# A change to a kernel

A Trainium2 kernel in Tile for eight cores. Each change is traced through the code before it is run; then its result is given, and at the end why.

## The inputs

From the reference program:

~~~python
kernel_name = 'mk_xattn_ffn_d2_seqx_r2_778531'
~~~

The reference program's inputs, by name, type and shape, before any split over the cores:

~~~text
x: bfloat16 [8, 512, 512]
ctx_768: bfloat16 [8, 512, 384]
L0_xattn_Wv: bfloat16 [256, 512]
L0_xattn_bv: bfloat16 [256]
L0_xattn_Wt: bfloat16 [256, 384]
L0_xattn_bt: bfloat16 [256]
L0_ffn_w1: bfloat16 [2048, 512]
L0_ffn_conv_w: bfloat16 [2048, 1, 3]
L0_ffn_conv_b: bfloat16 [2048]
L0_ffn_w2: bfloat16 [512, 2048]
L1_xattn_w_q: bfloat16 [512, 512]
L1_xattn_b_q: bfloat16 [512]
L1_xattn_w_k: bfloat16 [384, 512]
L1_xattn_b_k: bfloat16 [512]
L1_xattn_w_v: bfloat16 [384, 512]
L1_xattn_b_v: bfloat16 [512]
L1_xattn_w_o: bfloat16 [512, 512]
L1_xattn_b_o: bfloat16 [512]
L1_ffn_W_r: bfloat16 [512, 512]
L1_ffn_W_k: bfloat16 [512, 512]
L1_ffn_W_v: bfloat16 [512, 512]
L1_ffn_mu_r: bfloat16 [512]
L1_ffn_mu_k: bfloat16 [512]
~~~

## The kernel

This version passes the check below.

~~~python
from contextlib import ExitStack
from concourse import mybir
from concourse.masks import make_identity
F32 = mybir.dt.float32
BF16 = mybir.dt.bfloat16
U16 = mybir.dt.uint16
FP16 = mybir.dt.float16
ALU = mybir.AluOpType
ACT = mybir.ActivationFunctionType
AX = mybir.AxisListType
P = 128
GROUPS = [list(range(8))]
MAGIC = 12582912.0
EIGHT = ("core_a", "core_b", "hbm")
def input_shard_spec():
    return {
        "x": (EIGHT, None, None),
        "ctx_768": (EIGHT, None, None),
        "L0_ffn_w1": (EIGHT, None),
        "L0_ffn_w2": (None, EIGHT),
        "L1_ffn_W_r": (EIGHT, None),
        "L1_ffn_W_k": (EIGHT, None),
        "L1_ffn_W_v": (EIGHT, None),
    }
def kernel(tc, ins, outs):
    nc = tc.nc
    V, S, G, T = nc.vector, nc.scalar, nc.gpsimd, nc.tensor
    out = outs[0]
    with (
        tc.sbuf_pool(name="const", bufs=1) as cp,
        tc.sbuf_pool(name="work", bufs=2) as wp,
        tc.psum_pool(name="ps", bufs=1) as pp,
        ExitStack() as stack,
    ):
        def c(name, shape, dt=BF16):
            return cp.tile(shape, dt, name=name, tag=name)
        def w(name, shape, dt=BF16, bufs=2):
            return wp.tile(shape, dt, name=name, tag=name, bufs=bufs)
        def ca(name, shape, tag, dt=BF16):
            return cp.tile(shape, dt, name=name, tag=tag)
        def f512(name="f512"):
            return wp.tile([P, 512], F32, name=name, tag="f512", bufs=6)
        def one(shape, dt=F32):
            return pp.tile(shape, dt, name="one", tag="one", bufs=8)
        def send(cc, k, dst, src):
            return cc.remote_dma_broadcast_einops(dst, src, remote_sem=cc.sems[k], repeat="R p f -> S p R f")
        x_sb = ca("x_sb", [P, 4, 512], "x_sb")
        xr_ = ins["x"][0].rearrange("(i p) d -> p i d", p=P)
        nc.sync.dma_start(out=x_sb[:, 0:2, :], in_=xr_[:, 0:2, :])
        ctx = c("ctx", [P, 4, 384])
        nc.scalar.dma_start(out=ctx[:], in_=ins["ctx_768"][0].rearrange("(i p) d -> p i d", p=P))
        nc.sync.dma_start(out=x_sb[:, 2:4, :], in_=xr_[:, 2:4, :])
        Wt = c("Wt", [P, 2, 384])
        nc.scalar.dma_start(out=Wt[:], in_=ins["L0_xattn_Wt"][:, :].rearrange("(a p) d -> p a d", p=P))
        Wv = ca("Wv", [P, 2, 512], "Wv")
        nc.sync.dma_start(out=Wv[:], in_=ins["L0_xattn_Wv"][:, :].rearrange("(a p) d -> p a d", p=P))
        pro = ca("pro", [P, 4, 1024], "pro")
        w1s = pro[:, 0].rearrange("p (a d) -> p a d", a=2)
        nc.scalar.dma_start(out=w1s, in_=ins["L0_ffn_w1"][:, :].rearrange("(a p) d -> p a d", p=P))
        w2s = pro[:, 1].rearrange("p (a d) -> p a d", a=4)
        nc.sync.dma_start(out=w2s, in_=ins["L0_ffn_w2"][:, :].rearrange("(a p) h -> p a h", p=P))
        vecs0 = c("vecs0", [4, P])
        nc.gpsimd.dma_start(out=vecs0[0:2, :], in_=ins["L0_xattn_bv"][:].rearrange("(a p) -> a p", p=P))
        nc.gpsimd.dma_start(out=vecs0[2:4, :], in_=ins["L0_xattn_bt"][:].rearrange("(a p) -> a p", p=P))
        wrk = c("wrk", [P, 512])
        nc.scalar.dma_start(out=wrk[0:64, :], in_=ins["L1_ffn_W_r"][:, :])
        nc.sync.dma_start(out=wrk[64:128, :], in_=ins["L1_ffn_W_k"][:, :])
        wvv = c("wvv", [64, 512])
        nc.sync.dma_start(out=wvv[:], in_=ins["L1_ffn_W_v"][:, :])
        cw = c("cw", [16, 384])
        nc.sync.dma_start(out=cw[:], in_=ins["L0_ffn_conv_w"][:, :, :].rearrange("(a p) o j -> a (p o j)", p=P))
        wk = c("wk", [P, 3, 512])
        nc.sync.dma_start(out=wk[:], in_=ins["L1_xattn_w_k"][:, :].rearrange("(a p) d -> p a d", p=P))
        NV = 36
        vo = {}
        vecs = c("vecs", [NV, P])
        r0 = 0
        for nm, n in (("L0_ffn_conv_b", 16), ("L1_xattn_b_k", 4), ("L1_xattn_b_q", 4),
                      ("L1_xattn_b_v", 4), ("L1_ffn_mu_r", 4), ("L1_ffn_mu_k", 4)):
            nc.sync.dma_start(out=vecs[r0:r0 + n, :], in_=ins[nm][:].rearrange("(a p) -> a p", p=P))
            vo[nm] = r0
            r0 += n
        wvx = c("wvx", [P, 3, 512])
        nc.sync.dma_start(out=wvx[:], in_=ins["L1_xattn_w_v"][:, :].rearrange("(a p) d -> p a d", p=P))
        wq = c("wq", [P, 4, 512])
        nc.sync.dma_start(out=wq[:], in_=ins["L1_xattn_w_q"][:, :].rearrange("(a p) d -> p a d", p=P))
        wo = c("wo", [P, 4, 512])
        nc.sync.dma_start(out=wo[:], in_=ins["L1_xattn_w_o"][:, :].rearrange("(a p) d -> p a d", p=P))
        bo = c("bo", [P, 512])
        nc.sync.dma_start(out=bo[:], in_=ins["L1_xattn_b_o"][:].unsqueeze(0).to_broadcast([P, 512]))
        ident = c("ident", [P, P])
        make_identity(nc, ident[:])
        onesf = c("onesf", [P, P], F32)
        V.memset(onesf[:], 1.0)
        ones = c("ones", [P, P])
        V.memset(ones[:], 1.0)
        nhalf = c("nhalf", [P, 4], F32)
        G.memset(nhalf[:], -0.5)
        x3T = c("x3T", [P, 4, 514])
        G.memset(x3T[:, :, 0:2], 0.0)
        hsb = [c(f"hs{k}", [P, 2, 514]) for k in range(2)]
        for k in range(2):
            G.memset(hsb[k][:, :, 0:1], 0.0)
            G.memset(hsb[k][:, :, 513:514], 0.0)
        def col(nm, i):
            return vcol[:, vo[nm] + i:vo[nm] + i + 1]
        w12T = cp.tile([P, 16, 1024], BF16, name="w12T", tag="w12T")
        w1T = w12T[:, 0:8, :]
        w2T = w12T[:, 8:16, :]
        wffT = c("wffT", [P, 8, 768])
        totg = c("totg", [16, 8, 2], F32)
        wcc = stack.enter_context(tc.collective(replica_groups=GROUPS, shared_outs=[totg[:], w1T, w2T, wffT[:]], sems=4))
        def ev(eng, dst, src):
            if eng is S:
                S.copy(out=dst, in_=src)
            else:
                V.tensor_copy(dst, src)
        def normed(srcs):
            n = len(srcs)
            mv = w("mv", [P, 2, 2], F32, 6)
            for k, s in enumerate(srcs):
                st = w("bnst", [P, 6], F32, 4)
                V.bn_stats(out=st[:], in_=s)
                V.bn_aggr(out=mv[:, k, :], in_=st[:])
            rstd = w("rstd", [P, 2, 2], F32, 6)
            G.tensor_scalar(out=rstd[:, 1, 0:n], in0=mv[:, 0:n, 1], scalar1=1e-5, scalar2=None, op0=ALU.add)
            G.tensor_tensor(out=rstd[:, 0, 0:n], in0=rstd[:, 1, 0:n], in1=nhalf[:, 0:n], op=ALU.pow)
            xns = []
            for k, s in enumerate(srcs):
                xn = w("xn", [P, 512], BF16, 4)
                V.tensor_scalar(out=xn[:], in0=s, scalar1=mv[:, k, 0:1], scalar2=rstd[:, 0, k:k + 1], op0=ALU.subtract, op1=ALU.mult)
                xns.append(xn)
            return xns
        def flip(dst, srcs, nk, eng):
            n = len(srcs)
            ps = one([P, nk, n, P], BF16)
            for i, s in enumerate(srcs):
                for kt in range(nk):
                    T.transpose(ps[:, kt, i, :], s[:, kt * P:(kt + 1) * P], ident[:])
            ev(eng, dst, ps[:].rearrange("p k n f -> p k (n f)"))
        ctxT = c("ctxT", [P, 3, 512])
        xT = ca("xT", [P, 4, 512], "xT")
        WtT = ca("WtT", [P, 3, 256], "WtT")
        WvT = ca("WvT", [P, 4, 256], "WvT")
        pabs = c("pabs", [P, 2], F32)
        xn01 = normed([x_sb[:, i, :] for i in (0, 1)])
        xn23 = normed([x_sb[:, i, :] for i in (2, 3)])
        for k in range(2):
            junk = w("ta", [P, 1024], BF16, 3)
            S.activation(junk[:], pro[:, k], ACT.Abs, accum_out=pabs[:, k:k + 1])
        flip(ctxT[:, :, 0:256], [ctx[:, i, :] for i in (0, 1)], 3, V)
        flip(xT[:, :, 0:256], xn01, 4, S)
        flip(ctxT[:, :, 256:512], [ctx[:, i, :] for i in (2, 3)], 3, V)
        vps = one([P, 4], BF16)
        T.transpose(vps[:], vecs0[:], ident[0:4, 0:4])
        bvt = c("bvt", [P, 4], F32)
        V.tensor_copy(bvt[:], vps[:])
        flip(WtT[:], [Wt[:, a, :] for a in range(2)], 3, V)
        flip(xT[:, :, 256:512], xn23, 4, S)
        flip(WvT[:], [Wv[:, a, :] for a in range(2)], 4, V)
        ps = one([P, 2])
        T.matmul(ps[0:16, :], lhsT=onesf[:, 0:16], rhs=pabs[:], start=True, stop=True)
        tot = c("tot", [16, 2], F32)
        V.tensor_copy(tot[:], ps[0:16, :])
        inc0 = send(wcc, 3, totg[:], tot[:])
        wcc.wait_inc(wcc.sems[3], inc0, acquire=[totg[:]])
        w1raw = pro[:, 2]
        w2raw = pro[:, 3]
        ps = one([P, 4, 2, P], BF16)
        for kt in range(4):
            for a in range(2):
                T.transpose(ps[:, kt, a, :], w1s[:, a, kt * P:(kt + 1) * P], ident[:])
        S.copy(out=w1raw, in_=ps[:].rearrange("p k a f -> p (k a f)"))
        def project(dst, b0, wT, src, nk):
            y2 = w("ta", [P, 2, 512], BF16, 3)
            for m in range(2):
                ps = one([P, 512])
                for kt in range(nk):
                    T.matmul(ps[:], lhsT=wT[:, kt, m * P:(m + 1) * P], rhs=src[:, kt, :], start=kt == 0, stop=kt == nk - 1)
                bias = bvt[:, b0 + m:b0 + m + 1]
                V.tensor_scalar(out=dst[:, m, :], in0=ps[:], scalar1=bias, scalar2=None, op0=ALU.add)
                S.activation(y2[:, m, :], ps[:], ACT.Square, bias=bias)
            return y2
        def inv_norm(nm, y2):
            ps = one([P, 4])
            for i in range(4):
                for m in range(2):
                    T.matmul(ps[:, i:i + 1], lhsT=y2[:, m, i * P:(i + 1) * P], rhs=ones[:, 0:1], start=m == 0, stop=m == 1)
            ss = c(nm + "s", [P, 4], F32)
            V.tensor_scalar(out=ss[:], in0=ps[:], scalar1=1e-30, scalar2=None, op0=ALU.max)
            r = c(nm + "r", [P, 4], F32)
            G.tensor_tensor(out=r[:], in0=ss[:], in1=nhalf[:], op=ALU.pow)
            return ss, r
        tT = c("tT", [P, 2, 512])
        vT = c("vT", [P, 2, 512])
        t2 = project(tT, 2, WtT, ctxT, 3)
        v2 = project(vT, 0, WvT, xT, 4)
        ts_, rt = inv_norm("t", t2)
        vs_, rv = inv_norm("v", v2)
        rtp = one([P, 512])
        for i in range(4):
            dg = w("dgf", [P, P], F32, 4)
            V.tensor_scalar(out=dg[:], in0=ident[:], scalar1=rt[:, i:i + 1], scalar2=None, op0=ALU.mult)
            T.matmul(rtp[:, i * P:(i + 1) * P], lhsT=onesf[:], rhs=dg[:], start=True, stop=True)
        rts_ = ca("rts", [P, 512], "Wv", F32)
        S.copy(out=rts_[:], in_=rtp[:])
        si = c("si", [P, 4], F32)
        V.scalar_tensor_tensor(out=si[:], in0=vs_[:], scalar=1e8, in1=rv[:], op0=ALU.mult, op1=ALU.mult)
        tsum = c("tsum", [1, 2], F32)
        V.tensor_reduce(out=tsum[:], in_=totg[0:1].rearrange("p r f -> p f r"), axis=AX.X, op=ALU.add)
        ps = one([P, 2])
        T.matmul(ps[:], lhsT=onesf[0:1, :], rhs=tsum[:], start=True, stop=True)
        th = c("th", [P, 2], F32)
        V.tensor_scalar(out=th[:], in0=ps[:], scalar1=0.5 / (2048 * 512), scalar2=0.5e-5, op0=ALU.mult, op1=ALU.max)
        nth = c("nth", [P, 2], F32)
        V.tensor_scalar(out=nth[:], in0=th[:], scalar1=-1.0, scalar2=None, op0=ALU.mult)
        mean = c("mean", [P, 2], F32)
        V.tensor_scalar(out=mean[:], in0=th[:], scalar1=2.0, scalar2=None, op0=ALU.mult)
        def ternary(k, flat):
            ta = w("ta", [P, 1024], BF16, 3)
            tb = w("ta", [P, 1024], BF16, 3)
            V.tensor_scalar(out=ta[:], in0=flat, scalar1=th[:, k:k + 1], scalar2=None, op0=ALU.is_gt)
            V.tensor_scalar(out=tb[:], in0=flat, scalar1=nth[:, k:k + 1], scalar2=None, op0=ALU.is_lt)
            t = pro[:, k]
            V.tensor_tensor(out=t, in0=ta[:], in1=tb[:], op=ALU.subtract)
            return t
        inc1 = send(wcc, 0, w1T, ternary(0, w1raw))
        x1 = c("x1", [P, 4, 512], F32)
        xqT = ca("xqT", [P, 4, 512], "xqT")
        sm = c("sm", [P, 4, 8], F32)
        psds = []
        for i in range(4):
            ps = one([P, 512])
            for m in range(2):
                T.matmul(ps[:], lhsT=vT[:, m, i * P:(i + 1) * P], rhs=tT[:, m, :], start=m == 0, stop=m == 1)
            psds.append(ps)
        ds = []
        for i in range(4):
            A = f512()
            V.scalar_tensor_tensor(out=A[:], in0=rts_[:], scalar=si[:, i:i + 1], in1=psds[i][:], op0=ALU.min, op1=ALU.mult)
            V.scalar_tensor_tensor(out=x1[:, i, :], in0=A[:], scalar=rv[:, i:i + 1], in1=x_sb[:, i, :], op0=ALU.mult, op1=ALU.add, accum_out=sm[:, i, 0:1])
            V.tensor_scalar(out=sm[:, i, 1:2], in0=sm[:, i, 0:1], scalar1=-1.0 / 512, scalar2=None, op0=ALU.mult)
            d = f512()
            ds.append(d)
            S.activation(d[:], x1[:, i, :], ACT.Identity, bias=sm[:, i, 1:2])
            jk = w("jk", [P, 512])
            S.activation(jk[:], d[:], ACT.Square, accum_out=sm[:, i, 2:3])
            if i % 2 == 1:
                pr = slice(i - 1, i + 1)
                G.tensor_scalar(out=sm[:, pr, 3], in0=sm[:, pr, 2], scalar1=1.0 / 512, scalar2=1e-5, op0=ALU.mult, op1=ALU.add)
                G.tensor_tensor(out=sm[:, pr, 3], in0=sm[:, pr, 3], in1=nhalf[:, 0:2], op=ALU.pow)
        for pr in range(2):
            tl = (pr * 2, pr * 2 + 1)
            lo, hi = tl[0], tl[1] + 1
            for i in tl:
                V.tensor_reduce(out=sm[:, i, 4:5], in_=ds[i][:], axis=AX.X, op=ALU.max, apply_absolute_value=True)
            r_ = sm[:, lo:hi, 3]
            V.tensor_tensor(out=sm[:, lo:hi, 5], in0=sm[:, lo:hi, 4], in1=r_, op=ALU.mult)
            V.tensor_scalar(out=sm[:, lo:hi, 5], in0=sm[:, lo:hi, 5], scalar1=1e-5, scalar2=1.0 / 127.0, op0=ALU.max, op1=ALU.mult)
            V.reciprocal(out=sm[:, lo:hi, 6], in_=sm[:, lo:hi, 5])
            V.tensor_tensor(out=sm[:, lo:hi, 7], in0=sm[:, lo:hi, 6], in1=r_, op=ALU.mult)
            xqs = []
            for i in tl:
                d = ds[i]
                V.tensor_scalar(out=d[:], in0=d[:], scalar1=sm[:, i, 7:8], scalar2=MAGIC, op0=ALU.mult, op1=ALU.add)
                xq = w("xn", [P, 512], BF16, 4)
                V.tensor_scalar(out=xq[:], in0=d[:], scalar1=MAGIC, scalar2=sm[:, i, 5:6], op0=ALU.subtract, op1=ALU.mult)
                xqs.append(xq)
            flip(xqT[:, :, lo * P:hi * P], xqs, 4, S)
        ps = one([P, 2, 4, P], BF16)
        for hh in range(2):
            for a in range(4):
                T.transpose(ps[:, hh, a, :], w2s[:, a, hh * P:(hh + 1) * P], ident[:])
        S.copy(out=w2raw, in_=ps[:].rearrange("p k a f -> p (k a f)"))
        ps = one([P, NV], BF16)
        T.transpose(ps[:], vecs[:], ident[0:NV, 0:NV])
        vcol = c("vcol", [P, NV], F32)
        V.tensor_copy(vcol[:], ps[:])
        ps = one([P, 3, 16], BF16)
        for j in range(3):
            T.transpose(ps[:, j, :], cw[:].rearrange("a (p j) -> a p j", j=3)[:, :, j], ident[0:16, 0:16])
        cwc = c("cwc", [P, 16, 3])
        V.tensor_copy(cwc[:], ps[:].rearrange("p j m -> p m j"))
        kT = c("kT", [P, 4, 512])
        vat = c("vat", [P, 4, 512])
        for m in range(4):
            ps = one([P, 512])
            for kt in range(3):
                T.matmul(ps[:], lhsT=wk[:, kt, m * P:(m + 1) * P], rhs=ctxT[:, kt, :], start=kt == 0, stop=kt == 2)
            S.activation(kT[:, m, :], ps[:], ACT.Identity, bias=col("L1_xattn_b_k", m))
        for i in range(4):
            ps = one([P, 512])
            for kt in range(3):
                T.matmul(ps[:], lhsT=ctxT[:, kt, i * P:(i + 1) * P], rhs=wvx[:, kt, :], start=kt == 0, stop=kt == 2)
            S.copy(out=vat[:, i, :], in_=ps[:])
        inc2 = send(wcc, 1, w2T, ternary(1, w2raw))
        cws = c("cws", [P, 16, 3], F32)
        V.tensor_scalar(out=cws[:], in0=cwc[:], scalar1=mean[:, 0:1], scalar2=None, op0=ALU.mult)
        PEC = (0, 3, 6, 7)
        diag = c("diag", [P, 2 * len(PEC), 3, P])
        for k, mp in enumerate(PEC):
            m = mp * 2
            G.tensor_tensor(out=diag[:, 2 * k:2 * k + 2], in0=ident[:].unsqueeze(1).unsqueeze(1).to_broadcast([P, 2, 3, P]),
                            in1=cwc[:, m:m + 2, :].unsqueeze(3).to_broadcast([P, 2, 3, P]), op=ALU.mult)
        wcc.wait_inc(wcc.sems[0], inc1, acquire=[w1T])
        hsil = ca("hsil", [P, 16, 512], "hsil")
        hmax = c("hmax", [P, 2, 512])
        def silu_max(mp, a, src, **kw):
            m = mp * 2 + a
            S.activation(hsil[:, m, :], src, ACT.Silu, **kw)
            single = mp >= 6
            if not single and a == 0:
                return
            lo = m if single else m - 1
            n = m + 1 - lo
            ab = hmax if mp == 0 else w("ta", [P, 2, 512], BF16, 3)
            V.tensor_scalar(out=ab[:, 0:n].bitcast(U16), in0=hsil[:, lo:m + 1, :].bitcast(U16), scalar1=0x7FFF, scalar2=None, op0=ALU.bitwise_and)
            if mp > 0:
                V.tensor_tensor(out=hmax[:, 0:n], in0=hmax[:, 0:n], in1=ab[:, 0:n], op=ALU.max)
            if mp == 5:
                V.tensor_tensor(out=hmax[:, 0, :], in0=hmax[:, 0, :], in1=hmax[:, 1, :], op=ALU.max)
        for mp in range(8):
            ps = []
            for a in range(2):
                ps.append(one([P, 512]))
                for kt in range(4):
                    T.matmul(ps[a][:], lhsT=w1T[:, mp, kt * 256 + a * P:kt * 256 + (a + 1) * P], rhs=xqT[:, kt, :], start=kt == 0, stop=kt == 3)
            if mp in PEC:
                k = PEC.index(mp)
                hs = hsb[k % 2]
                for a in range(2):
                    S.activation(hs[:, a, 1:513], ps[a][:], ACT.Identity, scale=mean[:, 0:1])
                for a in range(2):
                    pc = one([P, 512])
                    for j in range(3):
                        T.matmul(pc[:], lhsT=diag[:, 2 * k + a, j, :], rhs=hs[:, a, j:j + 512], start=j == 0, stop=j == 2)
                    silu_max(mp, a, pc[:], bias=col("L0_ffn_conv_b", mp * 2 + a))
            else:
                ys = []
                for a in range(2):
                    m = mp * 2 + a
                    y = f512()
                    S.activation(y[:], ps[a][:], ACT.Identity, scale=cws[:, m, 1:2], bias=col("L0_ffn_conv_b", m))
                    V.scalar_tensor_tensor(out=y[:, 1:512], in0=ps[a][:, 0:511], scalar=cws[:, m, 0:1], in1=y[:, 1:512], op0=ALU.mult, op1=ALU.add)
                    V.scalar_tensor_tensor(out=y[:, 0:511], in0=ps[a][:, 1:512], scalar=cws[:, m, 2:3], in1=y[:, 0:511], op0=ALU.mult, op1=ALU.add)
                    ys.append(y)
                for a in range(2):
                    silu_max(mp, a, ys[a][:])
        wffr = c("wffr", [P, 4, 192])
        ps = one([P, 4, 256], BF16)
        for kt in range(4):
            T.transpose(ps[:, kt, 0:P], wrk[:, kt * P:(kt + 1) * P], ident[:])
            T.transpose(ps[:, kt, P:P + 64], wvv[:, kt * P:(kt + 1) * P], ident[0:64, 0:64])
        S.copy(out=wffr[:], in_=ps[:, :, 0:192])
        inc3 = send(wcc, 2, wffT[:], wffr[:].rearrange("p a d -> p (a d)"))
        wcc.wait_inc(wcc.sems[1], inc2, acquire=[w2T])
        wcc.wait_inc(wcc.sems[2], inc3, acquire=[wffT[:]])
        stack.close()
        wf = wffT[:].rearrange("p r (k q f) -> p r k q f", k=4, q=3)
        wkf = c("wkf", [P, 4, 512])
        for kt in range(4):
            G.tensor_copy(wkf[:, kt, :].rearrange("p (r f) -> p r f", r=8), wf[:, :, kt, 1, :])
        ps = one([P, 4, P], BF16)
        for i in range(4):
            T.transpose(ps[:, i, :], hmax[:, 0, i * P:(i + 1) * P], ident[:])
        hm = w("hm", [P, 4], F32)
        V.tensor_reduce(out=hm[:], in_=ps[:], axis=AX.X, op=ALU.max)
        V.tensor_scalar(out=hm[:], in0=hm[:], scalar1=1e-5, scalar2=1.0 / 127.0, op0=ALU.max, op1=ALU.mult)
        hscb = w("hscb", [P, 4])
        with nc.allow_low_precision("scale row is applied in bf16 and inverted from the same value"):
            V.reciprocal(out=hscb[:], in_=hm[:])
        ps = one([P, 512])
        for i in range(4):
            dg = w("dg", [P, P], BF16, 4)
            V.tensor_scalar(out=dg[:], in0=ident[:], scalar1=hscb[:, i:i + 1], scalar2=None, op0=ALU.mult)
            T.matmul(ps[:, i * P:(i + 1) * P], lhsT=ones[:], rhs=dg[:], start=True, stop=True)
        hrow = c("hrow", [P, 512])
        S.copy(out=hrow[:], in_=ps[:])
        hinv = w("hinv", [P, 4], F32)
        V.reciprocal(out=hinv[:], in_=hscb[:])
        V.tensor_scalar(out=hinv[:], in0=hinv[:], scalar1=mean[:, 1:2], scalar2=None, op0=ALU.mult)
        hq = hsil
        for m in range(16):
            h16 = w("h16", [P, 512], FP16)
            V.tensor_tensor(out=h16[:], in0=hsil[:, m, :], in1=hrow[:], op=ALU.mult)
            V.tensor_scalar(out=hq[:, m, :], in0=h16[:], scalar1=MAGIC, scalar2=MAGIC, op0=ALU.add, op1=ALU.subtract)
        bvb = ca("bvb", [P, 6, P], "WtT")
        for g in range(4):
            G.tensor_copy(bvb[:, g, :], col("L1_xattn_b_v", g).to_broadcast([P, P]))
        ps = one([P, 512])
        for g in range(4):
            T.matmul(ps[:], lhsT=bvb[:, g, :], rhs=wo[:, g, :], start=g == 0, stop=g == 3)
        bof = ca("bof", [P, 512], "WvT", F32)
        V.tensor_tensor(out=bof[:], in0=ps[:], in1=bo[:], op=ALU.add)
        x2b = ca("x2b", [P, 4, 512], "pro", F32)
        x2T = ca("x2T", [P, 4, 512], "xT")
        qT = ca("qT", [P, 4, 512], "xqT")
        oT = ca("oT", [P, 4, 512], "x_sb")
        sc = 1.0 / float(32.0 ** 0.5)
        def down(ch):
            pd = [one([P, 512]) for _ in range(2)]
            def part(lo, hi):
                for m in range(lo, hi):
                    for ii in range(2):
                        i = ch * 2 + ii
                        T.matmul(pd[ii][:], lhsT=hq[:, m, i * P:(i + 1) * P], rhs=w2T[:, m // 2, (m % 2) * 512:(m % 2 + 1) * 512], start=m == 0, stop=m == 15)
            return pd, part
        def stages_q(ch, pd):
            cs = slice(ch * 256, ch * 256 + 256)
            tl = (ch * 2, ch * 2 + 1)
            st = {}
            def s0():
                for ii, i in enumerate(tl):
                    V.scalar_tensor_tensor(out=x1[:, i, :], in0=pd[ii][:], scalar=hinv[:, i:i + 1], in1=x1[:, i, :], op0=ALU.mult, op1=ALU.add)
                st["xn"] = normed([x1[:, i, :] for i in tl])
            def s1():
                flip(x2T[:, :, cs], st["xn"], 4, V)
                for i in tl:
                    G.tensor_tensor(out=x2b[:, i, :], in0=x1[:, i, :], in1=bof[:], op=ALU.add)
            def s2(mm):
                ps = one([P, 2, 256])
                for a in range(2):
                    for kt in range(4):
                        T.matmul(ps[:, a, :], lhsT=wq[:, kt, (mm * 2 + a) * P:(mm * 2 + a + 1) * P], rhs=x2T[:, kt, cs], start=kt == 0, stop=kt == 3)
                for a in range(2):
                    V.tensor_scalar(out=qT[:, mm * 2 + a, cs], in0=ps[:, a, :], scalar1=col("L1_xattn_b_q", mm * 2 + a), scalar2=None, op0=ALU.add)
            return [s0, s1, lambda: s2(0), lambda: s2(1)]
        def attention(t0, n, fill):
            cs = slice(t0, t0 + n)
            nb = 512 // n
            sets = [(g, kp) for g in range(4) for kp in range(4 // nb)]
            def scores(s):
                g, kp = sets[s]
                pss = [one([P, nb, n]) for _ in range(4)]
                for b in range(nb):
                    kt = kp * nb + b
                    for j in range(4):
                        T.matmul(pss[j][:, b, :], lhsT=kT[j * 32:(j + 1) * 32, g, kt * P:(kt + 1) * P], rhs=qT[j * 32:(j + 1) * 32, g, cs], start=True, stop=True)
                return pss
            nxt = scores(0)
            for s, (g, kp) in enumerate(sets):
                if kp == 0:
                    po = one([P, 2, 256])
                    last = {}
                    pts = {}
                for j in range(4):
                    pt = w("pt", [P, nb, n], BF16, 14)
                    S.activation(pt[:], nxt[j][:], ACT.Exp, scale=sc)
                    for b in range(nb):
                        pts[kp * nb + b, j] = pt[:, b, :]
                if s + 1 < len(sets):
                    nxt = scores(s + 1)
                for b in range(nb):
                    kt = kp * nb + b
                    for j in range(4):
                        hd = (g * 4 + j) * 32
                        last[j] = T.matmul(po[j * 32:(j + 1) * 32, 0, 0:n], lhsT=vat[:, kt, hd:hd + 32], rhs=pts[kt, j], start=kt == 0, stop=kt == 3)
                if kp == 4 // nb - 1:
                    for kt in range(4):
                        for j in range(4):
                            mm = T.matmul(po[j * 32:(j + 1) * 32, 1, 0:n], lhsT=ones[:, 0:32], rhs=pts[kt, j], start=kt == 0, stop=kt == 3)
                            if kt == 0:
                                tc.add_manual_dep(mm.ins, last[j].ins.name, mybir.DependencyInfo(mybir.DependencyClass.NoSync, mybir.DependencyReason.DATA), reason="one accumulation group at a time in a bank")
                    rs_ = w("rs", [P, 256], F32)
                    V.reciprocal(out=rs_[:, 0:n], in_=po[:, 1, 0:n])
                    V.tensor_tensor(out=oT[:, g, cs], in0=po[:, 0, 0:n], in1=rs_[:, 0:n], op=ALU.mult)
                if fill:
                    fill.pop(0)()
        x3 = x1
        late = ca("late", [P, 16, 512], "hsil")
        xrT, xkT, kact = (late[:, 4 * k:4 * k + 4, :] for k in range(3))
        fin = late[:, 12:16, :].rearrange("p i d -> p (i d)")
        allf = cp.tile([P, 16384], BF16, name="allf", tag="w12T")
        def stages_tail(t0, n, hot):
            cs = slice(t0, t0 + n)
            tl = range(t0 // P, (t0 + n) // P)
            cur, prev = x3T[:, :, 2 + t0:2 + t0 + n], x3T[:, :, 1 + t0:1 + t0 + n]
            st = {}
            def s0():
                pss = []
                for i in tl:
                    ps = one([P, 512])
                    for g in range(4):
                        T.matmul(ps[:], lhsT=oT[:, g, i * P:(i + 1) * P], rhs=wo[:, g, :], start=g == 0, stop=g == 3)
                    pss.append(ps)
                for i, ps in zip(tl, pss):
                    V.tensor_tensor(out=x3[:, i, :], in0=ps[:], in1=x2b[:, i, :], op=ALU.add)
                st["xn"] = normed([x3[:, i, :] for i in tl])
            def s1():
                flip(cur, st["xn"], 4, S if hot else V)
                dif = w("dif", [P, 4, 256], BF16, 2)[:, :, 0:n]
                V.tensor_tensor(out=dif, in0=cur, in1=prev, op=ALU.subtract)
                for kt in range(4):
                    V.scalar_tensor_tensor(out=xkT[:, kt, cs], in0=dif[:, kt, :], scalar=col("L1_ffn_mu_k", kt), in1=prev[:, kt, :], op0=ALU.mult, op1=ALU.add)
                if hot:
                    for kt in range(4):
                        V.scalar_tensor_tensor(out=xrT[:, kt, cs], in0=dif[:, kt, :], scalar=col("L1_ffn_mu_r", kt), in1=prev[:, kt, :], op0=ALU.mult, op1=ALU.add)
                else:
                    G.tensor_tensor(out=dif, in0=dif, in1=vcol[:, vo["L1_ffn_mu_r"]:vo["L1_ffn_mu_r"] + 4].unsqueeze(2).to_broadcast([P, 4, n]), op=ALU.mult)
                    G.tensor_tensor(out=xrT[:, :, cs], in0=dif, in1=prev, op=ALU.add)
            mb = 512 // n
            def s2():
                for mm in range(4 // mb):
                    ps = one([P, mb, n])
                    for a in range(mb):
                        for kt in range(4):
                            T.matmul(ps[:, a, :], lhsT=wkf[:, kt, (mm * mb + a) * P:(mm * mb + a + 1) * P], rhs=xkT[:, kt, cs], start=kt == 0, stop=kt == 3)
                    kr = w("kr", [P, mb, n])
                    if hot:
                        S.activation(kr[:], ps[:], ACT.Relu)
                    else:
                        V.tensor_scalar(out=kr[:], in0=ps[:], scalar1=0.0, scalar2=None, op0=ALU.max)
                    V.tensor_tensor(out=kact[:, mm * mb:(mm + 1) * mb, cs], in0=kr[:], in1=kr[:], op=ALU.mult)
            def s3():
                st["r"] = []
                for i in tl:
                    ps = one([P, 512])
                    for kt in range(4):
                        T.matmul(ps[:], lhsT=xrT[:, kt, i * P:(i + 1) * P], rhs=wf[:, :, kt, 0, :], start=kt == 0, stop=kt == 3)
                    rt_ = f512()
                    S.activation(rt_[:], ps[:], ACT.Tanh, scale=0.5)
                    st["r"].append(rt_)
            def s4():
                for i, rt_ in zip(tl, st["r"]):
                    ps = one([P, 512])
                    for kt in range(4):
                        T.matmul(ps[:], lhsT=kact[:, kt, i * P:(i + 1) * P], rhs=wf[:, :, kt, 2, :], start=kt == 0, stop=kt == 3)
                    V.scalar_tensor_tensor(out=rt_[:], in0=rt_[:], scalar=1.0, in1=ps[:], op0=ALU.add, op1=ALU.mult)
                    V.scalar_tensor_tensor(out=fin[:, i * 512:(i + 1) * 512], in0=rt_[:], scalar=0.5, in1=x3[:, i, :], op0=ALU.mult, op1=ALU.add)
            return [s0, s1, s2, s3, s4]
        chunks = ((0, 256), (256, 128), (384, 128))
        fcc = [None]
        incs = {}
        def slot(k):
            t0, n = chunks[k]
            return allf[:, t0 * 32:(t0 + n) * 32].rearrange("p (r f) -> p r f", r=8)
        def put(k):
            t0, n = chunks[k]
            if fcc[0] is None:
                fcc[0] = stack.enter_context(tc.collective(replica_groups=GROUPS, shared_outs=[slot(j) for j in range(len(chunks))], sems=len(chunks)))
            incs[k] = send(fcc[0], k, slot(k), fin[:, t0 * 4:(t0 + n) * 4])
        def get(k):
            t0, n = chunks[k]
            fcc[0].wait_inc(fcc[0].sems[k], incs[k], acquire=[slot(k)])
            for i in range(n // P):
                nc.sync.dma_start(out=out[:, t0 + i * P:t0 + (i + 1) * P, :].rearrange("r p d -> p r d"), in_=slot(k).rearrange("p r (i d) -> p r i d", d=512)[:, :, i, :])
        def nop():
            pass
        pd0, part0 = down(0)
        part0(0, 16)
        q0 = stages_q(0, pd0)
        q0[0]()
        pd1, part1 = down(1)
        part1(0, 9)
        for f in q0[1:]:
            f()
        q1 = stages_q(1, pd1)
        attention(*chunks[0], [lambda: part1(9, 13), lambda: (part1(13, 16), q1[0]()), nop, q1[1], q1[2], q1[3]])
        f0 = stages_tail(*chunks[0], False)
        f1 = stages_tail(*chunks[1], True)
        attention(*chunks[1], f0[0:1] + [nop] + f0[1:2])
        attention(*chunks[2], [*f0[2:3], lambda: (f1[0](), f0[3]()), lambda: (f1[1](), f0[4](), put(0)), f1[2]])
        get(0)
        f1[3]()
        f2 = stages_tail(*chunks[2], True)
        f2[0]()
        f1[4]()
        put(1)
        for f in f2[1:]:
            f()
        put(2)
        get(1)
        get(2)
        stack.close()
~~~

## The check

Each version is built for the chip and then run in the instruction-level simulator with its race detector on. The run must end, and the outputs must be finite and agree with the reference within bounds. A version can fail by a data race, a semaphore race, a deadlock, NaN or inf, wrong values, a read of memory that it has not written, or a refusal by the build. The simulator fills memory that was never written with NaN and refuses most reads of bytes that still belong to an earlier tile. Tile gives a tile its slot at its first write; tiles of one tag take their slots in the order in which the code first writes them, while other ready work may be reordered; a deadlock over slots is found when the kernel is built.

## Change 1, to the kernel above

~~~diff
--- before.py
+++ after.py
@@ -71,6 +71,8 @@
         nc.sync.dma_start(out=cw[:], in_=ins["L0_ffn_conv_w"][:, :, :].rearrange("(a p) o j -> a (p o j)", p=P))
         wk = c("wk", [P, 3, 512])
         nc.sync.dma_start(out=wk[:], in_=ins["L1_xattn_w_k"][:, :].rearrange("(a p) d -> p a d", p=P))
+        wvx = c("wvx", [P, 3, 512])
+        nc.sync.dma_start(out=wvx[:], in_=ins["L1_xattn_w_v"][:, :].rearrange("(a p) d -> p a d", p=P))
         NV = 36
         vo = {}
         vecs = c("vecs", [NV, P])
@@ -80,8 +82,6 @@
             nc.sync.dma_start(out=vecs[r0:r0 + n, :], in_=ins[nm][:].rearrange("(a p) -> a p", p=P))
             vo[nm] = r0
             r0 += n
-        wvx = c("wvx", [P, 3, 512])
-        nc.sync.dma_start(out=wvx[:], in_=ins["L1_xattn_w_v"][:, :].rearrange("(a p) d -> p a d", p=P))
         wq = c("wq", [P, 4, 512])
         nc.sync.dma_start(out=wq[:], in_=ins["L1_xattn_w_q"][:, :].rearrange("(a p) d -> p a d", p=P))
         wo = c("wo", [P, 4, 512])
@@ -94,11 +94,15 @@
         V.memset(onesf[:], 1.0)
         ones = c("ones", [P, P])
         V.memset(ones[:], 1.0)
+        pick = c("pick", [P, 4, 32])
+        G.memset(pick[:], 0.0)
+        for g in range(4):
+            G.memset(pick[:, g, :].rearrange("p (a b) -> p a b", b=4)[:, :, g:g + 1], 1.0)
         nhalf = c("nhalf", [P, 4], F32)
         G.memset(nhalf[:], -0.5)
         x3T = c("x3T", [P, 4, 514])
         G.memset(x3T[:, :, 0:2], 0.0)
-        hsb = [c(f"hs{k}", [P, 2, 514]) for k in range(2)]
+        hsb = [ca(f"hs{k}", [P, 2, 514], f"hs{k}") for k in range(2)]
         for k in range(2):
             G.memset(hsb[k][:, :, 0:1], 0.0)
             G.memset(hsb[k][:, :, 513:514], 0.0)
@@ -234,6 +238,26 @@
             for m in range(2):
                 T.matmul(ps[:], lhsT=vT[:, m, i * P:(i + 1) * P], rhs=tT[:, m, :], start=m == 0, stop=m == 1)
             psds.append(ps)
+        ps = one([P, NV], BF16)
+        T.transpose(ps[:], vecs[:], ident[0:NV, 0:NV])
+        vcol = c("vcol", [P, NV], F32)
+        V.tensor_copy(vcol[:], ps[:])
+        ps = one([P, 3, 16], BF16)
+        for j in range(3):
+            T.transpose(ps[:, j, :], cw[:].rearrange("a (p j) -> a p j", j=3)[:, :, j], ident[0:16, 0:16])
+        cwc = c("cwc", [P, 16, 3])
+        V.tensor_copy(cwc[:], ps[:].rearrange("p j m -> p m j"))
+        kT = c("kT", [P, 4, 512])
+        vat = c("vat", [P, 4, 512])
+        def key_value(i):
+            ps = one([P, 512])
+            for kt in range(3):
+                T.matmul(ps[:], lhsT=wk[:, kt, i * P:(i + 1) * P], rhs=ctxT[:, kt, :], start=kt == 0, stop=kt == 2)
+            S.activation(kT[:, i, :], ps[:], ACT.Identity, bias=col("L1_xattn_b_k", i))
+            ps = one([P, 512])
+            for kt in range(3):
+                T.matmul(ps[:], lhsT=ctxT[:, kt, i * P:(i + 1) * P], rhs=wvx[:, kt, :], start=kt == 0, stop=kt == 2)
+            S.copy(out=vat[:, i, :], in_=ps[:])
         ds = []
         for i in range(4):
             A = f512()
@@ -245,6 +269,7 @@
             S.activation(d[:], x1[:, i, :], ACT.Identity, bias=sm[:, i, 1:2])
             jk = w("jk", [P, 512])
             S.activation(jk[:], d[:], ACT.Square, accum_out=sm[:, i, 2:3])
+            key_value(i)
             if i % 2 == 1:
                 pr = slice(i - 1, i + 1)
                 G.tensor_scalar(out=sm[:, pr, 3], in0=sm[:, pr, 2], scalar1=1.0 / 512, scalar2=1e-5, op0=ALU.mult, op1=ALU.add)
@@ -272,32 +297,11 @@
             for a in range(4):
                 T.transpose(ps[:, hh, a, :], w2s[:, a, hh * P:(hh + 1) * P], ident[:])
         S.copy(out=w2raw, in_=ps[:].rearrange("p k a f -> p (k a f)"))
-        ps = one([P, NV], BF16)
-        T.transpose(ps[:], vecs[:], ident[0:NV, 0:NV])
-        vcol = c("vcol", [P, NV], F32)
-        V.tensor_copy(vcol[:], ps[:])
-        ps = one([P, 3, 16], BF16)
-        for j in range(3):
-            T.transpose(ps[:, j, :], cw[:].rearrange("a (p j) -> a p j", j=3)[:, :, j], ident[0:16, 0:16])
-        cwc = c("cwc", [P, 16, 3])
-        V.tensor_copy(cwc[:], ps[:].rearrange("p j m -> p m j"))
-        kT = c("kT", [P, 4, 512])
-        vat = c("vat", [P, 4, 512])
-        for m in range(4):
-            ps = one([P, 512])
-            for kt in range(3):
-                T.matmul(ps[:], lhsT=wk[:, kt, m * P:(m + 1) * P], rhs=ctxT[:, kt, :], start=kt == 0, stop=kt == 2)
-            S.activation(kT[:, m, :], ps[:], ACT.Identity, bias=col("L1_xattn_b_k", m))
-        for i in range(4):
-            ps = one([P, 512])
-            for kt in range(3):
-                T.matmul(ps[:], lhsT=ctxT[:, kt, i * P:(i + 1) * P], rhs=wvx[:, kt, :], start=kt == 0, stop=kt == 2)
-            S.copy(out=vat[:, i, :], in_=ps[:])
         inc2 = send(wcc, 1, w2T, ternary(1, w2raw))
         cws = c("cws", [P, 16, 3], F32)
         V.tensor_scalar(out=cws[:], in0=cwc[:], scalar1=mean[:, 0:1], scalar2=None, op0=ALU.mult)
-        PEC = (0, 3, 6, 7)
-        diag = c("diag", [P, 2 * len(PEC), 3, P])
+        PEC = (0, 3, 5, 6, 7)
+        diag = ca("diag", [P, 2 * len(PEC), 3, P], "diag")
         for k, mp in enumerate(PEC):
             m = mp * 2
             G.tensor_tensor(out=diag[:, 2 * k:2 * k + 2], in0=ident[:].unsqueeze(1).unsqueeze(1).to_broadcast([P, 2, 3, P]),
@@ -351,7 +355,8 @@
         for kt in range(4):
             T.transpose(ps[:, kt, 0:P], wrk[:, kt * P:(kt + 1) * P], ident[:])
             T.transpose(ps[:, kt, P:P + 64], wvv[:, kt * P:(kt + 1) * P], ident[0:64, 0:64])
-        S.copy(out=wffr[:], in_=ps[:, :, 0:192])
+        S.copy(out=wffr[:, :, 0:P], in_=ps[:, :, 0:P])
+        S.activation(wffr[:, :, P:192], ps[:, :, P:192], ACT.Copy, scale=0.5)
         inc3 = send(wcc, 2, wffT[:], wffr[:].rearrange("p a d -> p (a d)"))
         wcc.wait_inc(wcc.sems[1], inc2, acquire=[w2T])
         wcc.wait_inc(wcc.sems[2], inc3, acquire=[wffT[:]])
@@ -405,7 +410,7 @@
                         i = ch * 2 + ii
                         T.matmul(pd[ii][:], lhsT=hq[:, m, i * P:(i + 1) * P], rhs=w2T[:, m // 2, (m % 2) * 512:(m % 2 + 1) * 512], start=m == 0, stop=m == 15)
             return pd, part
-        def stages_q(ch, pd):
+        def stages_q(ch, pd, ae):
             cs = slice(ch * 256, ch * 256 + 256)
             tl = (ch * 2, ch * 2 + 1)
             st = {}
@@ -414,7 +419,7 @@
                     V.scalar_tensor_tensor(out=x1[:, i, :], in0=pd[ii][:], scalar=hinv[:, i:i + 1], in1=x1[:, i, :], op0=ALU.mult, op1=ALU.add)
                 st["xn"] = normed([x1[:, i, :] for i in tl])
             def s1():
-                flip(x2T[:, :, cs], st["xn"], 4, V)
+                flip(x2T[:, :, cs], st["xn"], 4, ae)
                 for i in tl:
                     G.tensor_tensor(out=x2b[:, i, :], in0=x1[:, i, :], in1=bof[:], op=ALU.add)
             def s2(mm):
@@ -423,9 +428,14 @@
                     for kt in range(4):
                         T.matmul(ps[:, a, :], lhsT=wq[:, kt, (mm * 2 + a) * P:(mm * 2 + a + 1) * P], rhs=x2T[:, kt, cs], start=kt == 0, stop=kt == 3)
                 for a in range(2):
-                    V.tensor_scalar(out=qT[:, mm * 2 + a, cs], in0=ps[:, a, :], scalar1=col("L1_xattn_b_q", mm * 2 + a), scalar2=None, op0=ALU.add)
+                    if ae is S and a == 0:
+                        S.activation(qT[:, mm * 2 + a, cs], ps[:, a, :], ACT.Identity, bias=col("L1_xattn_b_q", mm * 2 + a))
+                    else:
+                        V.tensor_scalar(out=qT[:, mm * 2 + a, cs], in0=ps[:, a, :], scalar1=col("L1_xattn_b_q", mm * 2 + a), scalar2=None, op0=ALU.add)
             return [s0, s1, lambda: s2(0), lambda: s2(1)]
-        def attention(t0, n, fill):
+        difs = [ca(f"dif{k}", [P, 1028], f"hs{k}") for k in range(2)]
+        ous = ca("ous", [P, 30 * 64], "diag", F32)
+        def attention(t0, n, fill, pooled):
             cs = slice(t0, t0 + n)
             nb = 512 // n
             sets = [(g, kp) for g in range(4) for kp in range(4 // nb)]
@@ -437,6 +447,9 @@
                     for j in range(4):
                         T.matmul(pss[j][:, b, :], lhsT=kT[j * 32:(j + 1) * 32, g, kt * P:(kt + 1) * P], rhs=qT[j * 32:(j + 1) * 32, g, cs], start=True, stop=True)
                 return pss
+            if pooled:
+                psum = one([P, n])
+                oU = []
             nxt = scores(0)
             for s, (g, kp) in enumerate(sets):
                 if kp == 0:
@@ -455,7 +468,16 @@
                     for j in range(4):
                         hd = (g * 4 + j) * 32
                         last[j] = T.matmul(po[j * 32:(j + 1) * 32, 0, 0:n], lhsT=vat[:, kt, hd:hd + 32], rhs=pts[kt, j], start=kt == 0, stop=kt == 3)
-                if kp == 4 // nb - 1:
+                if pooled:
+                    for b in range(nb):
+                        kt = kp * nb + b
+                        for j in range(4):
+                            T.matmul(psum[j * 32:(j + 1) * 32, :], lhsT=pick[:, g, :], rhs=pts[kt, j], start=g == 0 and kt == 0, stop=g == 3 and kt == 3)
+                    if kp == 4 // nb - 1:
+                        u = ous[:, t0 * 4 + g * n:t0 * 4 + (g + 1) * n]
+                        S.copy(out=u, in_=po[:, 0, 0:n])
+                        oU.append(u)
+                elif kp == 4 // nb - 1:
                     for kt in range(4):
                         for j in range(4):
                             mm = T.matmul(po[j * 32:(j + 1) * 32, 1, 0:n], lhsT=ones[:, 0:32], rhs=pts[kt, j], start=kt == 0, stop=kt == 3)
@@ -466,6 +488,13 @@
                     V.tensor_tensor(out=oT[:, g, cs], in0=po[:, 0, 0:n], in1=rs_[:, 0:n], op=ALU.mult)
                 if fill:
                     fill.pop(0)()
+            if pooled:
+                rc = w("rs", [P, 256], F32)
+                V.reciprocal(out=rc[:, 0:n], in_=psum[:])
+                for g in range(4):
+                    rb = w("rb", [P, 256], F32)
+                    V.stream_shuffle(out=rb[:, 0:n], in_=rc[:, 0:n], mask=[g] * 32)
+                    V.tensor_tensor(out=oT[:, g, cs], in0=oU[g], in1=rb[:, 0:n], op=ALU.mult)
         x3 = x1
         late = ca("late", [P, 16, 512], "hsil")
         xrT, xkT, kact = (late[:, 4 * k:4 * k + 4, :] for k in range(3))
@@ -487,9 +516,9 @@
                     V.tensor_tensor(out=x3[:, i, :], in0=ps[:], in1=x2b[:, i, :], op=ALU.add)
                 st["xn"] = normed([x3[:, i, :] for i in tl])
             def s1():
-                flip(cur, st["xn"], 4, S if hot else V)
-                dif = w("dif", [P, 4, 256], BF16, 2)[:, :, 0:n]
-                V.tensor_tensor(out=dif, in0=cur, in1=prev, op=ALU.subtract)
+                flip(cur, st["xn"], 4, S)
+                dif = difs[0 if hot and t0 == 384 else 1 if hot else 0][:, 0:4 * n].rearrange("p (k f) -> p k f", k=4)
+                (V if hot else G).tensor_tensor(out=dif, in0=cur, in1=prev, op=ALU.subtract)
                 for kt in range(4):
                     V.scalar_tensor_tensor(out=xkT[:, kt, cs], in0=dif[:, kt, :], scalar=col("L1_ffn_mu_k", kt), in1=prev[:, kt, :], op0=ALU.mult, op1=ALU.add)
                 if hot:
@@ -510,7 +539,7 @@
                         S.activation(kr[:], ps[:], ACT.Relu)
                     else:
                         V.tensor_scalar(out=kr[:], in0=ps[:], scalar1=0.0, scalar2=None, op0=ALU.max)
-                    V.tensor_tensor(out=kact[:, mm * mb:(mm + 1) * mb, cs], in0=kr[:], in1=kr[:], op=ALU.mult)
+                    (V if hot else G).tensor_tensor(out=kact[:, mm * mb:(mm + 1) * mb, cs], in0=kr[:], in1=kr[:], op=ALU.mult)
             def s3():
                 st["r"] = []
                 for i in tl:
@@ -526,7 +555,7 @@
                     for kt in range(4):
                         T.matmul(ps[:], lhsT=kact[:, kt, i * P:(i + 1) * P], rhs=wf[:, :, kt, 2, :], start=kt == 0, stop=kt == 3)
                     V.scalar_tensor_tensor(out=rt_[:], in0=rt_[:], scalar=1.0, in1=ps[:], op0=ALU.add, op1=ALU.mult)
-                    V.scalar_tensor_tensor(out=fin[:, i * 512:(i + 1) * 512], in0=rt_[:], scalar=0.5, in1=x3[:, i, :], op0=ALU.mult, op1=ALU.add)
+                    (V if hot else G).tensor_tensor(out=fin[:, i * 512:(i + 1) * 512], in0=rt_[:], in1=x3[:, i, :], op=ALU.add)
             return [s0, s1, s2, s3, s4]
         chunks = ((0, 256), (256, 128), (384, 128))
         fcc = [None]
@@ -548,22 +577,23 @@
             pass
         pd0, part0 = down(0)
         part0(0, 16)
-        q0 = stages_q(0, pd0)
+        q0 = stages_q(0, pd0, S)
         q0[0]()
         pd1, part1 = down(1)
         part1(0, 9)
         for f in q0[1:]:
             f()
-        q1 = stages_q(1, pd1)
-        attention(*chunks[0], [lambda: part1(9, 13), lambda: (part1(13, 16), q1[0]()), nop, q1[1], q1[2], q1[3]])
+        q1 = stages_q(1, pd1, S)
+        attention(*chunks[0], [lambda: part1(9, 13), lambda: (part1(13, 16), q1[0]()), nop, q1[1], q1[2], q1[3]], True)
         f0 = stages_tail(*chunks[0], False)
         f1 = stages_tail(*chunks[1], True)
-        attention(*chunks[1], f0[0:1] + [nop] + f0[1:2])
-        attention(*chunks[2], [*f0[2:3], lambda: (f1[0](), f0[3]()), lambda: (f1[1](), f0[4](), put(0)), f1[2]])
+        f2 = stages_tail(*chunks[2], True)
+        attention(*chunks[1], f0[0:1] + [nop] + f0[1:2], True)
+        attention(*chunks[2], [*f0[2:4], lambda: (f0[4](), f1[0](), put(0)), f1[1]], False)
         get(0)
+        f1[2]()
+        f2[0]()
         f1[3]()
-        f2 = stages_tail(*chunks[2], True)
-        f2[0]()
         f1[4]()
         put(1)
         for f in f2[1:]:
~~~

### Trace

1. The hunks, in order.
- `wvx` load moves ahead of the `vecs` loads on the sync queue.
- New `pick` [P,4,32] bf16, set by GpSimd; the `hsb` tiles keep tags `hs0`/`hs1`.
- `vcol`, `cwc`, `kT` and `vat` move up before the `ds` loop; `key_value(i)` runs in that loop. PSUM tag `one`, 8 slots.
- `PEC` gains 5; `diag` becomes [P,10,3,128].
- `wffr` evacuation splits, with 0.5 on columns 128:192.
- `stages_q` takes an engine; its flip and one bias add go to ScalarE.
- `difs` reuse `hs0`/`hs1`; `ous` reuses `diag`.
- `attention` gains `pooled`, with `psum`, `oU`, `rb` and `stream_shuffle`.
- The tail: ScalarE flip, GpSimd work when not hot, final add without 0.5.
- Call order: `f2` is built early, and the fills are rearranged.

2. Moved reads. `key_value` reads `wk`, `wvx`, `ctxT`, and `vcol` through `col`. The two `flip(ctxT...)` calls and both loads stand earlier; `V.tensor_copy(vcol[:], ps[:])` precedes the loop. `cwc` is next used by `cws` and `diag`, later still. Closed.

3. Do PSUM slots suffice in the `ds` loop? `psds` holds 4, the `vcol` and `cwc` tiles take 2, and `key_value(0)` takes 2: 8. `key_value(1)` takes slots freed by the copies to `vcol` and `cwc`, by `kT`/`vat` evacuations, or by the first `A`. Each freeing instruction depends only on earlier-written tiles: `A` needs `rts_`, `si` and `psds[i]`. There is no cycle. The order of `f512` tiles (A, d, A, d, ...) is unchanged.

4. `PEC = (0, 3, 5, 6, 7)`. Indices k are 0..4, so `diag[:, 2 * k:2 * k + 2]` ends at 8:10, equal to the new size 10. Trip mp=0 uses `hsb[0]`, mp=5 (k=2) `hsb[0]`, mp=7 (k=4) `hsb[0]`; dependencies order these reuses, and zero columns 0 and 513 are never overwritten. Does the special case `mp == 5` in `silu_max` still run? The PEC branch calls it for a=0 (returns) and a=1, where lo=10, n=2, and `hmax[:, 1]` is folded into `hmax[:, 0]`. Trips 6 and 7 then use `hmax[:, 0:1]`. The mean is applied once, through `scale=mean[:, 0:1]` on `hs`, while `diag` comes from unscaled `cwc`. Rounding matches the other PEC trips.

5. The half factor. Columns of `wffr` per kt are 0:64 W_r, 64:128 W_k and 128:192 W_v, by the two transposes of `wrk` and `wvv`. Only 128:192 is scaled, and halving bf16 is exact barring underflow. Before: `0.5*(tanh+1)*ps + x3`. Now `ps` is half, and the last instruction adds `x3`. The values agree for both hot and cold tails. Both pieces are written before `inc3 = send(...)` reads all of `wffr`.

6. Space. `diag` grows 6144 to 7680 bytes, +1536; `pick` +256; `rb` 2 x 1024 = +2048; the work tag `dif` goes, -2 x 2048 = -4096. The net is -256 bytes. `ous` is 1920 x 4 = 7680, equal to `diag`; each `difs` is 1028 x 2 = 2056, equal to `hs`. The largest `ous` index is 1024 + 4 x 128 = 1536, below 1920. No overflow.

7. Reused tags. Does `ous` meet live `diag`? Its first write is `S.copy(out=u, in_=po[:, 0, 0:n])`, after every convolution read in the code. `difs[0]` and `difs[1]` are first written in tail `s1`, after mp=7. With one buffer each, Tile makes the new tile wait for the old tile's accessors, none of which depends on the new one. Within `difs`, cold f0 takes 0 over 1024 elements, f1 takes 1, f2 takes 0 over 512: one tile, with dependencies tracked. Every read covers just-written bytes.

8. Pooled sum meaning. `pick[:, g, r]` is 1 where r mod 4 = g. So `psum[j*32 + r]` accumulates only head (r mod 4, j), and zero from the other g. The shuffle with `mask=[g] * 32` takes partition g within each quadrant, i.e. row j*32+g, the sum for head (g,j). `po` rows j*32.. hold that head's values. Product and layout of `oT[:, g, cs]` agree. No row of `psum` is zero at the reciprocal, since every r selects some g.

9. Written bits. `start=g == 0 and kt == 0` fires once per j. The Trainium skill's PSUM page says a first matmul clears the bank only on the quadrants it writes; M=32 at j*32 is one quadrant, so j=1 does not clear j=0. `psum` has its own slot, and two live tiles never share a bank. Chunk 0 (n=256): set 0 does kt 0,1, set 1 kt 2,3, set 7 the last with g=3, kt=3. In `po`, pooled form leaves the second half untouched and unread; the manual dependency stands only in the other branch. K is 128, so no differing row tiles meet in either bank.

10. PSUM slots in chunk 0. `psum = one([P, n])` precedes `scores(0)`, but the slot comes at the first write, after `po`. On entry `pd1` holds 2. `scores(0)` gives 6. After its exps, `scores(1)` 4 + `pd1` 2 + `po` + `psum` = 8. Would the next request stall forever? It is `scores(2)`, which follows exps of `scores(1)`; those need no later slot. `fill[0]` only continues `pd1`; `fill[1]` finishes it and frees 2. Middle, set 4: scores 4 + psum 1 + po 1 + the fill's tile 1 = 7. Last, set 7: no new scores and no fill. No cycle.

11. Chunk 1: n=128, nb=4, four sets. Set 0: `scores(1)` 4 + `psum` + `po` + two tiles of `f0[0]` = 8, and `po` is freed by its copy. Chunk 2 is not pooled; `f0[2]` and `f0[3]` free their tiles by Relu-like max and tanh. The 14 `pt` buffers: in pooled form each set's 4 are consumed inside the set. Closed.

12. Stage order. `f0[0]` reads `oT` of chunk 0, whose writes end attention 0. `f0[1]` is in attention 1, set 2. Then in attention 2: s2, s3, then s4, `f1[0]`, `put(0)`, then `f1[1]`. `f1[0]` needs `oT` chunk 1, done. `f1[1]` reads `prev` column 257, written by f0's flip; `f2[1]` runs after `f1[1]`. `put(0)` follows `f0[4]`, which writes `fin` tiles 0 and 1. `f2[0]` stands after attention 2. Building f2 early only makes views. Semaphore indices are unchanged, one per chunk.

13. Engine legality. New GpSimd work reads `cur`, `prev`, `kr`, `rt_`, `x3`: all SBUF; `ps` goes only to ScalarE or VectorE. `V.stream_shuffle` moves 4-byte SBUF data within quadrants. `V.reciprocal` has one PSUM input; the `oT` product has two SBUF inputs, both from partition 0. GpSimd's in-place update of `dif` follows VectorE's `xkT` reads by tracked dependency. The 8 strided `memset` writes to `pick` overlap the zero fill; Tile orders them.

14. Weighing. No fault was met. The riskiest new access is the `psum` accumulation held through whole attention passes, closed by its per-quadrant single `start` and the count of 8 slots in step 10. The remaining doubt is the exact fit of 8 slots and extra bf16 rounding in mp=5. The forecast is that the version passes.

Verdict before the run: it passes the check (chance of passing: 87 in 100).

### Result

The version passed the check.

## Why change 1 passed

A near version produced NaN or inf:

~~~text
concourse.bass_interp.WorkerFailure: Worker process crashed during simulation: 1 (exit code 1), 2 (exit code 1), 3 (exit code 1), 4 (exit code 1), 5 (exit code 1), 6 (exit code 1), 7 (exit code 1), 8 (exit code 1)
Worker 1 raised bass_rust.NonfiniteError: rs_1328 has 28672 nonfinite elements, 87.5%
(The other workers' errors are in this exception's `raised`, and on stderr.)
~~~

From that version to this one:

~~~diff
--- before.py
+++ after.py
@@ -98,5 +98,5 @@
         G.memset(pick[:], 0.0)
         for g in range(4):
-            G.memset(pick[:, g, g:g + 1], 1.0)
+            G.memset(pick[:, g, :].rearrange("p (a b) -> p a b", b=4)[:, :, g:g + 1], 1.0)
         nhalf = c("nhalf", [P, 4], F32)
         G.memset(nhalf[:], -0.5)
~~~

The easiest place to break is the pooled softmax denominator. `V.reciprocal(out=rc[:, 0:n], in_=psum[:])` inverts all 128 rows of `psum`, yet each row is filled only by the `pick[:, g, :]` columns that hold a 1.

In this version the strided `G.memset` sets every column r with r mod 4 = g. Over the four g, each of a quadrant's 32 rows gets one head's sum of exponentials. Every denominator is then nonzero, and `stream_shuffle` with `mask=[g] * 32` takes row g of each quadrant.

The near version wrote only `G.memset(pick[:, g, g:g + 1], 1.0)`, so columns 4 to 31 stayed zero for every g. Those 28 rows of each quadrant accumulated exact zeros, and their reciprocal is infinite. That is 4 × 28 = 112 of 128 rows, or 87.5%; over 256 columns it is 28672, both figures of the message. The named tile `rs_1328` fits `rc = w("rs", [P, 256], F32)` in the first call, where n = 256.

The shuffle takes its values only from rows 0 to 3 of each quadrant, so by the code those infinities would not have entered `oT`; the check rejects them on the way (outcome with that check off: not run). The deciding rule, that nonfinite elements fail, comes from the message and the stated check.

On a chip. No chip run of this version is shown, and a pass in the simulator leaves that open.

The trace in hindsight. The forecast was right. Step 8 decided it: `psum[j*32 + r]` receives head (r mod 4, j), and "No row of `psum` is zero at the reciprocal, since every r selects some g". The near version's 87.5% confirms that this was the critical property.

Step 13 is false in "The 8 strided `memset` writes to `pick`": the loop `for g in range(4)` issues four, each covering 8 columns per partition. Its conclusion, that Tile orders them after the zero fill, does not depend on the count.

The pass settles the slot-fit doubt and the mp=5 rounding doubt from step 14 for the simulator.

To carry over. When a selector matrix spreads sums over only some output rows and a reciprocal covers all rows, check that each row receives a nonzero sum, including rows whose values a later shuffle does not take.
